# A change to a kernel

A Trainium2 kernel in raw Bass. Each change is traced through the code before it is run; then its result is given, and at the end why.

## The inputs

The reference program's inputs, by name, type and shape:

~~~text
x: float32 [8, 128, 256]
ctx_2048: float32 [8, 128, 256]
L0_attn_Wq: float32 [256, 256]
L0_attn_Wk: float32 [256, 256]
L0_attn_Wv: float32 [256, 256]
L0_attn_Wo: float32 [256, 256]
L0_xattn_ssm_kernel: float32 [16, 256]
L0_xattn_D: float32 [16]
L0_ffn_gate_W_packed: int32 [2048, 128]
L0_ffn_gate_scales: float32 [2048, 8]
L0_ffn_up_W_packed: int32 [2048, 128]
L0_ffn_up_scales: float32 [2048, 8]
L0_ffn_down_W_packed: int32 [256, 1024]
L0_ffn_down_scales: float32 [256, 64]
~~~

## The kernel

This version passes the check below. Parts that the changes do not touch are left out, as marked.

~~~python
from contextlib import ExitStack
import concourse.bass as bass
from concourse import mybir
F32, F16, BF16, I32 = mybir.dt.float32, mybir.dt.float16, mybir.dt.bfloat16, mybir.dt.int32
F8, U8 = mybir.dt.float8e4, mybir.dt.uint8
ACT = mybir.ActivationFunctionType
ALU = mybir.AluOpType
AX = mybir.AxisListType
P = 128
B = 8
D = 256
CHUNKS = D // P
H = 16
DH = D // H
HD = 8
NPAIR = 5
NUNIQ = 36
NSLOT = 8
DIAG = 11
YROW = 52
MLP = 2048
STEPS = MLP // D
UNITS = STEPS * 4
RW = 4
HALF = 512
EPS = 1e-5
SCALE = 1.0 / 128 ** 0.5
NEG = -1.0e30
W_GAIN = 16.0
MAX_GAIN = 8.0
DECODE_GAIN = 2.0 ** 6 * W_GAIN
UP_SCALE = 1.0 / W_GAIN
def build(nc, x_d, ctx_d, wqkv_d, wo_d, ker_d, skip_d, gu_scale_d, down_scale_d, codes_d, out_d):
    scr = nc.dram_tensor("qk_scratch", (2, 2, 2, DH, H, HALF), F16, kind="Internal").ap()
    kscr = nc.dram_tensor("kscr", (H, 384, 2), F16, kind="Internal").ap()
    ctx = ExitStack()
    with ctx:
        def sb(name, shape, dt=F32):
            return ctx.enter_context(nc.sbuf_tensor(name, shape, dt))
        def sem(name):
            return ctx.enter_context(nc.semaphore(name))
        def view(ap, dims, offset=0):
            return bass.AP(ap.tensor, ap.offset + offset, [list(ap.ap[0])] + [list(d) for d in dims])
        X = sb("X", [P, B, D])
        XN = sb("XN", [P, B, D])
        xTh = sb("xTh", [P, CHUNKS, B * P], F16)
        xTl = sb("xTl", [P, CHUNKS, B * P], F16)
        w16 = sb("w16", [P, 2, CHUNKS, 3, D], F16)
        wqkvh, wqkvl = w16[:, 0], w16[:, 1]
        W32 = w16[:, :, :, :, :].rearrange("p a b c d -> p (a b c d)").bitcast(F32).rearrange("p (n w) -> p n w", n=2)
        wo = sb("wo", [P, CHUNKS, D])
        Ys = sb("Ys", [P, H, 2, B, YROW])
        arena = sb("arena", [P, 9728])
        kx = arena[:, 0:3072].rearrange("p (m b h i) -> p m b h i", m=2, b=B, h=H)
        KVR = 4
        KV = arena[:, 3072:5632].bitcast(F16).rearrange("p (r m s n) -> p r m s n", r=KVR, m=2, s=2)
        T = arena[:, 5632:9728].bitcast(F16).rearrange("p (h l s) -> p h l s", h=H, s=2)
        KPR = 2
        kvp = sb("kvp", [P, KPR, 2, 320])
        taps = sb("taps", [H, 384])
        taps16 = sb("taps16", [H, 384, 2], F16)
        Z = arena[:, 0:4096].rearrange("p (r n) -> p r n", r=2)
        spare = XN[:, :, :].rearrange("p b d -> p (b d)")
        xh32 = xTh[:, :, :].rearrange("p c t -> p (c t)").bitcast(F32)
        xl32 = xTl[:, :, :].rearrange("p c t -> p (c t)").bitcast(F32)
        SOON = 2
        def codes(j):
            return (spare[:, 0:768] if j < SOON else arena[:, 5632 + 768 * (j % 2):6400 + 768 * (j % 2)]).bitcast(I32)
        def scales(j):
            return spare[:, 768:1536] if j < SOON else arena[:, 7168 + 768 * (j % 2):7936 + 768 * (j % 2)]
        def bits(j):
            return (xh32[:, 0:384] if j < SOON else arena[:, 8704:9088]).bitcast(I32)
        def bits2(j):
            return (xl32[:, 0:768] if j < SOON else arena[:, 4608:5376]).bitcast(I32)
# ... lines 75 to 80 left out
        QK = sb("QK", [P, 2, 2, H // 2, HALF], F16)
        late = QK[:, 0].rearrange("p a b c -> p (a b c)").bitcast(F32)
        VR = 4
        val = late[:, 0:2048].rearrange("p (r t) -> p r t", r=VR)
        IR = 4
# ... lines 86 to 88 left out
        PR = 4
        PT = sb("PT", [P, PR, 4, P])
# ... lines 91 to 102 left out
        R = sb("R", [P, 2, 2 * H, HD])
# ... lines 104 to 123 left out
        psum = ctx.enter_context(nc.psum_tensor("bank", [P, 8, 512], F32))
# ... lines 125 to 129 left out
        s_toep = [sem(f"s_toep{g}") for g in range(2)]
# ... lines 131 to 146 left out
        s_kscr = sem("s_kscr")
        s_kv = [sem("s_kv0"), sem("s_kv1")]
        s_kvh = sem("s_kvh")
        s_kvl = [sem("s_kvl0"), sem("s_kvl1")]
        s_y, s_ys = [sem(f"s_y{c}") for c in range(2)], [sem(f"s_ys{c}") for c in range(2)]
# ... lines 152 to 174 left out
        s_ilv = sem("s_ilv")
        s_fin, s_out = sem("s_fin"), sem("s_out")
        block = ctx.enter_context(nc.Block())
        CONV_EARLY = 8
        EARLY = 4
        DECODE_AHEAD = 7
        WARM = (13, 2, 1)
        ORDER = ([(j, n, g) for g in range(2) for j in range(EARLY) for n in range(2)]
                 + [(j, n, g) for j in range(EARLY, STEPS) for n in range(2) for g in range(2)])
        last_of = {j: u for u, (j, _, _) in enumerate(ORDER)}
        def late_decode(u, at):
            j, rest = divmod(u - at + DECODE_AHEAD, 4)
            return [j] if rest == 0 and EARLY <= j < STEPS else []
        def lo_done(u):
            return (s_ilv, u + 1) if u < 2 * EARLY - 1 else (s_il, u - 2 * EARLY + 2)
        def conv_bank(h, lc):
            return bank[2 + (2 * h + lc) % 4] if h < CONV_EARLY else bank[6 + lc]
        def head_group(g):
            return g % 2, [4 * (g // 2) + j for j in range(4)]
        def load_codes(q, j):
            r = j % 2
            if j == 0:
                q.wait_ge(s_xt, 4)
            if j == SOON:
                for lc in range(2):
                    q.wait_ge(s_y[lc], H)
            before = j - 1 if j < SOON else j - 2
            if before >= 0:
                q.wait_ge(s_w32, 2 * (before + 1))
            q.dma_start(codes(j), codes_d[j]).then_inc(s_code[r], 16)
            q.dma_start(scales(j)[:, 0:512], bass.AP(
                gu_scale_d.tensor, gu_scale_d.offset + j * 8 * 512,
                [[512, 8], [0, 16], [1, 512]])).then_inc(s_code[r], 16)
            q.dma_start(scales(j)[:, 512:768], bass.AP(
                down_scale_d.tensor, down_scale_d.offset + j * 8 * D,
                [[D, 8], [0, 16], [1, D]])).then_inc(s_code[r], 16)
        @block.sync
        def _(sp):
            def load_x(pr, n):
                sp.dma_start(X[:, 2 * pr:2 * pr + 2 * n, :],
                             x_d[2 * pr:2 * pr + 2 * n].rearrange("b t d -> t b d")).then_inc(s_x[pr], 16)
            def load_w(w):
                sp.dma_start(wqkv32[:, :, w, :],
                             wqkv_d[w].rearrange("(c p) n -> p c n", p=P)).then_inc(s_w[w], 16)
            def load_ctx(m):
                sp.dma_start(kx[:, m], ctx_d[m]).then_inc(s_ctx[m], 16)
            def load_skip():
                sp.dma_start(taps[:, :], ker_d).then_inc(s_skip, 16)
                sp.dma_start(skip[:, :], bass.AP(skip_d.tensor, skip_d.offset,
                                                 [[1, H], [1, 1]])).then_inc(s_skip, 16)
            def store_taps():
                sp.wait_ge(s_tap, 3)
                sp.dma_start(kscr, taps16[:, :, :]).then_inc(s_kscr, 16)
            def load_toeplitz(g):
                sp.wait_ge(s_kscr, 16)
                sp.dma_start(T[:, 8 * g:8 * g + 8, :, :].rearrange("p h l s -> p h (l s)"),
                             bass.AP(kscr.tensor, kscr.offset + 2 + 8 * g * 768,
                                     [[2, P], [768, 8], [1, 2 * D]])).then_inc(s_toep[g], 16)
            def load_wo():
                sp.dma_start(wo[:, :, :], wo_d.rearrange("(c p) n -> p c n", p=P)).then_inc(s_w[3], 16)
            def fill_minus():
                sp.wait_ge(s_const, 2)
                for g in range(2):
                    for par in range(2):
                        sp.dma_start(QK[64 * par + 48:64 * par + 50, g, 1],
                                     view(minus, [[0, H // 2], [1, HALF]])).then_inc(s_minus, 16)
            def store_qk(g, k, m):
                sp.wait_ge(s_qkl, 4 * g + 2 * k + m + 1)
                for part in range(2):
                    sp.dma_start(scr[g, k, part, :, 8 * m:8 * m + 8],
                                 nat[g][k][:, m, part, :]).then_inc(s_scr[2 * g + k], 16)
            def pack_qk(g, k):
                sp.wait_ge(s_scr[2 * g + k], 64)
                for par in range(2):
                    for first, parts, row in ((0, 2, 0), (0, 1, 32)) if k == 0 else ((0, 1, 0), (0, 2, 16)):
                        src = scr[g, k, first:first + parts, :, par::2].rearrange("s d h t -> (s d) h t")
                        rows = 64 * par + row
                        sp.dma_start(QK[rows:rows + 16 * parts, g, k, :, :],
                                     src).then_inc(s_pack[g][k], 16)
            def max_rows(b):
                sp.wait_ge(s_mt, b + 1)
                for par in range(2):
                    rows = 64 * par + 48
                    sp.dma_start(QK[rows:rows + 2, b // 4, 0, :, P * (b % 4):P * (b % 4) + P],
                                 mT[H * par:H * par + H, b % 2, :]).then_inc(s_rows[b % 2], 16)
            def early_codes(j):
                load_codes(sp, j)
# ... lines 262 to 295 left out
            early_codes(3)
            max_rows(5)
            max_rows(6)
            max_rows(7)
            for j in range(EARLY, STEPS):
                load_codes(sp, j)
            for b in range(0, B, 2):
                sp.wait_ge(s_fin, b + 2)
                sp.dma_start(out_d[b:b + 2].rearrange("b t d -> t b d"), XN[:, b:b + 2, :]).then_inc(s_out, 16)
            sp.wait_ge(s_out, 16 * B // 2)
        @block.gpsimd
        def _(pool):
            g_ = nc.gpsimd
            z = [0]
            def own(ins):
                z[0] += 1
                ins.then_inc(s_zero, 1)
                pool.wait_ge(s_zero, z[0])
            own(g_.memset(ident[:, :], 0.0))
            g_.affine_select(out=ident[:, :], in_=ident[:, :], compare_op=ALU.not_equal, fill=1.0, base=0,
# ... lines 316 to 319 left out
            def rstds(ln, n0, n):
                if ln == 0:
                    own(g_.tensor_scalar(veps[:, n0:n0 + n], mv[:, n0:n0 + n, 1], EPS, None, ALU.add))
                    g_.tensor_tensor(rstd[:, n0:n0 + n], veps[:, n0:n0 + n], nhalf[:, n0:n0 + n],
                                     ALU.pow).then_inc(s_rstd[ln], n)
                else:
                    own(g_.tensor_tensor(rstd[:, n0:n0 + n], veps[:, n0:n0 + n], nhalf[:, n0:n0 + n], ALU.pow))
                    g_.tensor_scalar(shift[:, n0:n0 + 1], mv[:, n0:n0 + 1, 0], rstd[:, n0:n0 + 1], -1.0,
                                     ALU.mult, ALU.mult).then_inc(s_rstd[ln], 1)
            def rstd_x(n0, n):
                pool.wait_ge(s_mv[0], n0 + n)
                rstds(0, n0, n)
            def make_ones():
                g_.memset(vaug[:, :, :, DH:DH + 1], 1.0).then_inc(s_const, 1)
# ... lines 334 to 338 left out
            for m, keep, base in ((above, ALU.is_ge, 0), (below, ALU.is_ge, -1)):
                sign = 1 if m is above else -1
                own(g_.memset(m[:, :], 0.0))
                for rows in half:
                    own(g_.affine_select(out=m[rows, :], in_=m[rows, :], compare_op=keep, fill=NEG, base=base,
                                         pattern=[[-sign, 65]], channel_multiplier=sign))
            own(g_.memset(identb[:, :], 0.0))
            g_.affine_select(out=identb[:, :], in_=identb[:, :], compare_op=ALU.not_equal, fill=1.0, base=0,
                             pattern=[[-1, P]], channel_multiplier=1).then_inc(s_const, 1)
            def products(h):
                m = 1
                if h >= KPR:
                    pool.wait_ge(s_kvl[1], h - KPR + 1)
                a = kx[:, m, :, h, :]
                g_.tensor_tensor(
                    view(kvp[:, h % KPR, m, :], [[40, B], [8, NPAIR], [1, HD]]),
                    view(a, [[12 * H, B], [0, NPAIR], [1, HD]]),
                    view(a, [[12 * H, B], [1, NPAIR], [1, HD]]), ALU.mult).then_inc(s_kv[1], 1)
            def kv_lo(h):
                pool.wait_ge(s_kvh, h + 1)
                g_.tensor_tensor(KV[:, h % KVR, 1, 1, :], kvp[:, h % KPR, 1, :], KV[:, h % KVR, 1, 0, :],
                                 ALU.subtract).then_inc(s_kvl[1], 1)
            pool.wait_ge(s_ctx[1], 16)
            for h in range(KPR):
                products(h)
            own(g_.memset(later[:, :], 1.0))
# ... lines 365 to 372 left out
            def max_pieces(b):
                r = b % 2
                pool.wait_ge(s_mhi, b + 1)
                hi = view(mp[:, r], [[16, 2], [4, 2], [1, 4]])
                lo = view(mp[:, r], [[16, 2], [4, 2], [1, 4]], 8)
                by_half = [[4, 2], [8, 2], [1, 4]]
                g_.tensor_tensor(lo, view(ms[:, r], by_half), hi, ALU.subtract).then_inc(s_mch, 1)
            def conv_products(b, lc):
                r = b % 2
                if lc == 0:
                    pool.wait_ge(s_qx, b + 1)
                    if b >= 2:
                        pool.wait_ge(s_r, 2 * (b - 1))
                if b == 0:
                    pool.wait_ge(s_wrap, 8)
                rows, convolved, q = 1024 * lc, YROW * (B * lc + b), 16 * H * lc
                every = [2 * B * YROW, H]
                g_.tensor_tensor(view(Z[:, r], [[64, H], [1, NPAIR], [NSLOT, HD]], rows),
                                 view(Ys[:, 0, 0], [every, [DIAG, NPAIR], [1, HD]], convolved),
                                 view(qx[:, r], [[16, H], [1, NPAIR], [1, HD]], q), ALU.mult).then_inc(s_z, 1)
                g_.tensor_tensor(view(Z[:, r], [[64, H], [1, 3], [NSLOT, HD]], rows + NPAIR),
                                 view(Ys[:, 0, 0], [every, [DIAG - 1, 3], [1, HD]], convolved + DIAG - 1),
                                 view(qx[:, r], [[16, H], [-1, 3], [1, HD]], q + 7), ALU.mult).then_inc(s_z, 1)
            def decode_scale(j, nib):
                if nib == 0:
                    pool.wait_ge(s_bits, 5 * j + 5)
                    pool.wait_ge(s_code[j % 2], 48 * (j // 2 + 1))
                    if j == 0:
                        pool.wait_ge(s_v, B)
                    else:
                        pool.wait_ge(s_ffl, j)
                g_.tensor_tensor(W32[:, nib, :], bits(j)[:, 192 * nib:192 * nib + 192].bitcast(F8),
                                 scales(j), ALU.mult).then_inc(s_w32, 1)
            def act_lo(u):
                pool.wait_ge(s_ih, u + 1)
                if u >= IR:
                    pool.wait_ge(s_down, u - IR + 1)
                g_.tensor_tensor(il[:, u % IR], val[:, u % VR], ih[:, u % IR], ALU.subtract).then_inc(s_il, 1)
            def rstd_cross(b):
                pool.wait_ge(s_veps[1], b + 1)
                rstds(1, b, 1)
            def rstd_ffn(b):
                pool.wait_ge(s_veps[2], b + 1)
                rstds(2, b, 1)
            kv_lo(0)
            products(2)
            kv_lo(1)
            products(3)
            kv_lo(2)
            products(4)
            kv_lo(3)
            products(5)
            kv_lo(4)
            products(6)
            kv_lo(5)
            products(7)
            kv_lo(6)
            products(8)
            kv_lo(7)
            products(9)
            kv_lo(8)
            products(10)
            kv_lo(9)
            products(11)
            kv_lo(10)
            products(12)
            max_pieces(0)
            kv_lo(11)
            products(13)
# ... lines 442 to 500 left out
        def _(sc):
            s_ = nc.scalar
            def weight_hi(w):
                sc.wait_ge(s_w[w], 16)
                s_.activation(wqkvh[:, :, w, :], wqkv32[:, :, w, :], ACT.Copy).then_inc(s_wh, 1)
            def x_hi(pr):
                sc.wait_ge(s_xt, pr + 1)
                s_.activation(xTh[:, :, 256 * pr:256 * pr + 256].rearrange("p c (b t) -> p b c t", b=2),
                              bank[pr % 2][:, :].rearrange("p (b c t) -> p b c t", b=2, c=2),
                              ACT.Copy).then_inc(s_xth, 1)
            def q_hi(g, n):
                sc.wait_ge(s_qk, 4 * g + n + 1)
                s_.activation(nat[g][n // 2][:, n % 2, 0, :], bank[2 + n][:, :],
                              ACT.Copy).then_inc(s_qkh, 1)
            def v_out(b):
                sc.wait_ge(s_v, b + 1)
                s_.activation(vaug[:, b, :, 0:DH],
                              bank[6 + b % 2][:, 0:D].rearrange("p (h d) -> p h d", h=H),
                              ACT.Copy).then_inc(s_vs, 1)
            def kv_hi(h):
                for m in range(2):
                    sc.wait_ge(s_kv[m], h + 1)
                    if h >= KVR:
                        sc.wait_ge(s_y[m], h - KVR + 1)
                s_.activation(KV[:, h % KVR, :, 0, :], kvp[:, h % KPR, :, :], ACT.Copy).then_inc(s_kvh, 1)
            def conv_out(h, lc):
                sc.wait_ge(s_y[lc], h + 1)
                s_.activation(view(Ys[:, h, lc], [[YROW, B], [DIAG, NPAIR], [1, HD]]),
                              conv_bank(h, lc)[:, 0:320].rearrange("p (b d m) -> p b d m", b=B, d=NPAIR),
                              ACT.Copy).then_inc(s_ys[lc], 1)
            def wrap_round(g):
                for lc in range(2):
                    sc.wait_ge(s_ys[lc], 4 * g + 4)
                rows = Ys[:, 4 * g, 0]
                every = [YROW, 4 * 2 * B]
                s_.activation(view(rows, [every, [1, 4]], 4 * DIAG + 4), view(rows, [every, [1, 4]], 4 * DIAG),
                              ACT.Copy).then_inc(s_wrap, 1)
                s_.activation(view(rows, [every, [DIAG, 3], [1, 3]], HD),
                              view(rows, [every, [DIAG, 3], [1, 3]], DIAG + 5), ACT.Copy).then_inc(s_wrap, 1)
            def max_hi(b):
                sc.wait_ge(s_ms, b + 1)
                if b >= 2:
                    sc.wait_ge(s_mpt, b - 1)
                s_.activation(view(mp[:, b % 2], [[16, 2], [4, 2], [1, 4]]),
                              view(ms[:, b % 2], [[4, 2], [8, 2], [1, 4]]), ACT.Copy).then_inc(s_mhi, 1)
                exp_max(b)
            def exp_max(b):
                sc.wait_ge(s_ms, b + 1)
                if b >= 4:
                    sc.wait_ge(s_och, 4 * (b - 4) + 1)
                s_.activation(em[:, b % 4, :], ms[:, b % 2], ACT.Exp, scale=-SCALE * MAX_GAIN).then_inc(s_em, 1)
            def probs(b, p):
                n = 2 * b + p
                sc.wait_ge(s_stt, n + 1)
                if n >= 2:
                    sc.wait_ge(s_pv, 2 * (n - 1))
                s_.activation(PT[:, 2 * (n % 2):2 * (n % 2) + 2].rearrange("p g h t -> p g (h t)"), psum[:, 2:4, :],
                              ACT.Exp, scale=SCALE).then_inc(s_exp, 1)
            def pv_out(b):
                sc.wait_ge(s_pv, 4 * b + 4)
                if b >= 2:
                    sc.wait_ge(s_tok, b - 1)
                else:
                    sc.wait_ge(s_scr[3], 64)
                s_.activation(pvs[:, b % 2, :], bank[4 + b % 2][:, :], ACT.Copy).then_inc(s_pvs, 1)
            def w_hi_step(j):
                sc.wait_ge(s_w32, 2 * (j + 1))
                if j == 0:
                    for n in range(3):
                        sc.wait_ge(s_scr[n], 64)
                if j == 2:
                    sc.wait_ge(s_wl, 3)
                if j >= RW:
                    sc.wait_ge(s_down, last_of[j - RW] + 1)
                s_.activation(Wh[j % RW], W32[:, :, :], ACT.Copy, scale=DECODE_GAIN).then_inc(s_ffh, 1)
            def act_hi(u):
                sc.wait_ge(s_act, u + 1)
                if u >= IR:
                    sc.wait_ge(s_down, u - IR + 1)
                s_.activation(ih[:, u % IR], val[:, u % VR], ACT.Copy).then_inc(s_ih, 1)
            def gate_gelu(u):
                if u == 0:
                    sc.wait_ge(s_s, 2 * B)
                    sc.wait_ge(s_stt, 2 * B)
                sc.wait_ge(s_g, u + 1)
                if u >= VR:
                    sc.wait_ge(*lo_done(u - VR))
                s_.activation(val[:, u % VR], bank[2 * (u % 2)][:, :], ACT.Gelu_apprx_tanh,
                              scale=1.0 / W_GAIN).then_inc(s_gel, 1)
            def ln_eps(ln, b):
                sc.wait_ge(s_mv[ln], b + 1)
                s_.activation(veps[:, b:b + 1], mv[:, b, 1:2], ACT.Identity, bias=eps[:, 0:1]).then_inc(s_veps[ln], 1)
            def ln_apply(ln, b):
                sc.wait_ge(s_x1 if ln == 1 else s_x2, b + 1)
                sc.wait_ge(s_rstd[ln], b + 1)
                if ln == 1 and b == 0:
                    sc.wait_ge(s_w32, 2 * SOON)
                s_.activation(XN[:, b, :], X[:, b, :], ACT.Identity, bias=shift[:, b:b + 1],
                              scale=rstd[:, b:b + 1]).then_inc(s_xn[ln], 1)
            def take_heads(b):
                sc.wait_ge(s_ot, b + 1)
                if b >= 2:
                    sc.wait_ge(s_proj, b - 1)
                s_.activation(oT[:, b % 2], bank[7][:, 0:D].rearrange("p (c t) -> p c t", c=2),
                              ACT.Copy).then_inc(s_ott, 1)
            def take_out(b):
                sc.wait_ge(s_proj, b + 1)
                s_.activation(X[:, b, :], bank[7][:, 0:D], ACT.Copy).then_inc(s_x1, 1)
            def take_max(b):
                sc.wait_ge(s_mpt, b + 1)
                if b >= 2:
                    sc.wait_ge(s_rows[b % 2], 32 * (b // 2))
                s_.activation(mT[:, b % 2, :], bank[7][0:2 * H, 0:P],
                              ACT.Copy).then_inc(s_mt, 1)
            def take_query(b):
                sc.wait_ge(s_qt, b + 1)
                if b >= 2:
                    sc.wait_ge(s_z, 4 * (b - 2) + 4)
                s_.activation(view(qx[:, b % 2], [[16, 2 * H], [HD, 2], [1, HD]]),
                              view(bank[6][:, :], [[HD, 2 * H], [0, 2], [1, HD]]),
                              ACT.Copy).then_inc(s_qx, 1)
            def take_ffn(b):
                sc.wait_ge(s_yt, b + 1)
                s_.activation(xTh[:, :, P * b:P * b + P],
                              bank[7][:, 0:D].rearrange("p (c t) -> p c t", c=2),
                              ACT.Copy).then_inc(s_yth, 1)
            def decode_hi(j):
                w_hi_step(j)
# ... lines 629 to 633 left out
            q_hi(0, 0)
            q_hi(0, 1)
            q_hi(0, 2)
            x_hi(2)
            x_hi(3)
            v_out(0)
            kv_hi(0)
            q_hi(0, 3)
            q_hi(1, 0)
            kv_hi(1)
            q_hi(1, 1)
            kv_hi(2)
            v_out(1)
            q_hi(1, 2)
            q_hi(1, 3)
            v_out(2)
            kv_hi(3)
            v_out(3)
            v_out(4)
            conv_out(0, 0)
            kv_hi(4)
            conv_out(0, 1)
            conv_out(1, 0)
            kv_hi(5)
            conv_out(1, 1)
            conv_out(2, 0)
            kv_hi(6)
            v_out(5)
            conv_out(2, 1)
            kv_hi(7)
            conv_out(3, 0)
            conv_out(3, 1)
            wrap_round(0)
            conv_out(4, 0)
            kv_hi(8)
            conv_out(4, 1)
            v_out(6)
            conv_out(5, 0)
            v_out(7)
            conv_out(5, 1)
            kv_hi(9)
            conv_out(6, 0)
            conv_out(6, 1)
            conv_out(7, 0)
            kv_hi(10)
            conv_out(7, 1)
            wrap_round(1)
            max_hi(0)
            conv_out(8, 0)
            conv_out(8, 1)
            kv_hi(11)
            take_max(0)
            kv_hi(12)
            conv_out(9, 0)
            conv_out(9, 1)
# ... lines 689 to 826 left out
            for u in range(2 * EARLY, UNITS):
                gate_gelu(u)
                act_hi(u - 1)
                for j in late_decode(u, 3):
                    w_hi_step(j)
            act_hi(UNITS - 1)
        @block.vector
        def _(ve):
            v_ = nc.vector
            def ln_stats(ln, b):
                v_.bn_stats(out=stats[:, b, :], in_=X[:, b, :]).then_inc(s_st[ln], 1)
                ve.wait_ge(s_st[ln], b + 1)
                v_.bn_aggr(out=mv[:, b, :], in_=stats[:, b, :]).then_inc(s_mv[ln], 1)
            def stats_x(b):
                if b in (0, 2, 4):
                    ve.wait_ge(s_x[b // 2], 16)
                ln_stats(0, b)
            def apply_x(b):
                ln_apply(0, b, 2 * (b // 2) + 2 if b < 4 else B)
            def ln_apply(ln, b, n):
                ve.wait_ge(s_rstd[ln], n)
                v_.tensor_scalar(XN[:, b, :], X[:, b, :], mv[:, b, 0:1], rstd[:, b:b + 1],
                                 ALU.subtract, ALU.mult).then_inc(s_xn[ln], 1)
            def x_lo(pr):
                ve.wait_ge(s_xth, pr + 1)
                v_.tensor_tensor(xTl[:, :, 256 * pr:256 * pr + 256].rearrange("p c (b t) -> p b c t", b=2),
                                 bank[pr % 2][:, :].rearrange("p (b c t) -> p b c t", b=2, c=2),
                                 xTh[:, :, 256 * pr:256 * pr + 256].rearrange("p c (b t) -> p b c t", b=2),
                                 ALU.subtract).then_inc(s_xtl, 1)
            def weight_lo(w):
                ve.wait_ge(s_wh, w + 1)
                v_.tensor_tensor(wqkvl[:, :, w, :], wqkv32[:, :, w, :], wqkvh[:, :, w, :],
                                 ALU.subtract).then_inc(s_wl, 1)
            def q_lo(g, n):
                ve.wait_ge(s_qkh, 4 * g + n + 1)
                v_.tensor_tensor(nat[g][n // 2][:, n % 2, 1, :], bank[2 + n][:, :],
                                 nat[g][n // 2][:, n % 2, 0, :], ALU.subtract).then_inc(s_qkl, 1)
            def products(h):
                if h == 0:
                    ve.wait_ge(s_ctx[0], 16)
                if h >= KPR:
                    ve.wait_ge(s_kvl[0], h - KPR + 1)
                a = kx[:, 0, :, h, :]
                v_.tensor_tensor(view(kvp[:, h % KPR, 0, :], [[40, B], [8, NPAIR], [1, HD]]),
                                 view(a, [[12 * H, B], [0, NPAIR], [1, HD]]),
                                 view(a, [[12 * H, B], [1, NPAIR], [1, HD]]), ALU.mult).then_inc(s_kv[0], 1)
            def kv_lo(h):
                ve.wait_ge(s_kvh, h + 1)
                v_.tensor_tensor(KV[:, h % KVR, 0, 1, :], kvp[:, h % KPR, 0, :], KV[:, h % KVR, 0, 0, :],
                                 ALU.subtract).then_inc(s_kvl[0], 1)
            def split_taps():
                ve.wait_ge(s_skip, 32)
                v_.tensor_tensor(taps[:, 128:129], taps[:, 128:129], skip[:, :], ALU.add).then_inc(s_tap, 1)
                ve.wait_ge(s_tap, 1)
                v_.tensor_copy(out=taps16[:, :, 0], in_=taps[:, :]).then_inc(s_tap, 1)
                ve.wait_ge(s_tap, 2)
                v_.tensor_tensor(taps16[:, :, 1], taps[:, :], taps16[:, :, 0], ALU.subtract).then_inc(s_tap, 1)
            def pair_max(b, p):
                n = 2 * b + p
                if p == 0 and b >= 2:
                    ve.wait_ge(s_mch, b - 1)
                ve.wait_ge(s_s, n + 1)
                v_.tensor_reduce(mx[:, b % 2, 8 * p:8 * p + 8],
                                 psum[:, 0:2, :].rearrange("p g (h t) -> p (g h) t", h=4),
                                 AX.X, ALU.max).then_inc(s_max, 1)
                if p == 1:
                    ve.wait_ge(s_max, n + 1)
                    if b == 0:
                        ve.wait_ge(s_const, 6)
                    if b >= 2:
                        ve.wait_ge(s_em, b - 1)
                    v_.tensor_scalar(ms[:, b % 2], mx[:, b % 2], guard[:, 0:1], 1.0 / MAX_GAIN,
                                     ALU.max, ALU.mult).then_inc(s_ms, 1)
# ... lines 900 to 927 left out
            def codes_join(j):
                t = bits2(j)
                v_.tensor_scalar(t[:, 0:192], t[:, 192:384], 4, None,
                                 ALU.logical_shift_left).then_inc(s_bits, 1)
                ve.wait_ge(s_bits, 5 * j + 4)
                if j >= 1:
                    ve.wait_ge(s_w32, 2 * j)
                v_.scalar_tensor_tensor(out=bits(j), in0=t[:, 0:384], scalar=-0x7F7F7F80, in1=t[:, 384:768],
                                        op0=ALU.bitwise_and, op1=ALU.bitwise_or).then_inc(s_bits, 1)
            def w_lo(j):
                ve.wait_ge(s_ffh, j + 1)
                v_.scalar_tensor_tensor(out=Wl[j % RW].rearrange("p a b -> p (a b)"),
                                        in0=W32[:, :, :].rearrange("p a b -> p (a b)"), scalar=DECODE_GAIN,
                                        in1=Wh[j % RW].rearrange("p a b -> p (a b)"),
                                        op0=ALU.mult, op1=ALU.subtract).then_inc(s_ffl, 1)
            def sum_slots(b, half):
                ve.wait_ge(s_z, 4 * b + 2 * half + 2)
                if half == 0 and b >= 2:
                    ve.wait_ge(s_rt, b - 1)
                v_.tensor_reduce(R[:, b % 2, H * half:H * half + H],
                                 view(Z[:, b % 2], [[NSLOT, H * HD], [1, NSLOT]], 1024 * half),
                                 AX.X, ALU.add).then_inc(s_r, 1)
            def gate_up(u):
                ve.wait_ge(s_gel, u + 1)
                ve.wait_ge(s_u, u + 1)
                v_.scalar_tensor_tensor(out=val[:, u % VR], in0=bank[2 * (u % 2) + 1][:, :], scalar=UP_SCALE,
                                        in1=val[:, u % VR], op0=ALU.mult, op1=ALU.mult).then_inc(s_act, 1)
            def act_lo(u):
                ve.wait_ge(s_ih, u + 1)
                if u >= IR:
                    ve.wait_ge(s_down, u - IR + 1)
                v_.tensor_tensor(il[:, u % IR], val[:, u % VR], ih[:, u % IR], ALU.subtract).then_inc(s_ilv, 1)
            def stats_ffn(b):
                ve.wait_ge(s_rt, b + 1)
                v_.tensor_tensor(X[:, b, :], X[:, b, :], bank[6][:, 0:D], ALU.add).then_inc(s_x2, 1)
                ve.wait_ge(s_x2, b + 1)
                ln_stats(2, b)
            def stats_cross(b):
                ve.wait_ge(s_x1, b + 1)
                ln_stats(1, b)
            def ffn_lo(b):
                ve.wait_ge(s_yth, b + 1)
                v_.tensor_tensor(xTl[:, :, P * b:P * b + P],
                                 bank[7][:, 0:D].rearrange("p (c t) -> p c t", c=2),
                                 xTh[:, :, P * b:P * b + P], ALU.subtract).then_inc(s_ytl, 1)
            def decode_codes(j):
                codes_split(j)
                codes_join(j)
# ... lines 976 to 997 left out
            apply_x(6)
            apply_x(7)
            q_lo(0, 1)
            x_lo(2)
            x_lo(3)
            q_lo(0, 2)
            kv_lo(0)
            products(1)
            q_lo(0, 3)
            products(2)
            kv_lo(1)
            q_lo(1, 0)
            q_lo(1, 1)
            kv_lo(2)
            q_lo(1, 2)
            products(3)
            q_lo(1, 3)
            products(4)
            kv_lo(3)
            products(5)
            kv_lo(4)
            products(6)
            kv_lo(5)
            products(7)
            kv_lo(6)
            products(8)
            kv_lo(7)
            products(9)
            kv_lo(8)
            pair_max(0, 0)
            products(10)
            kv_lo(9)
            pair_max(0, 1)
            products(11)
            pair_max(1, 0)
            kv_lo(10)
            products(12)
            kv_lo(11)
# ... lines 1036 to 1137 left out
            for b in range(B):
                if b in (0, 4, 6):
                    ve.wait_ge(s_down, UNITS - 1 + b // 4 + b // 6)
                v_.scalar_tensor_tensor(out=XN[:, b, :], in0=bank[4 + b // 2][:, D * (b % 2):D * (b % 2) + D],
                                        scalar=1.0 / W_GAIN, in1=X[:, b, :],
                                        op0=ALU.mult, op1=ALU.add).then_inc(s_fin, 1)
        @block.tensor
        def _(pe):
# ... lines 1146 to 1148 left out
            def keep_busy(n):
                for i in range(n):
                    mmul(bank[6 + i % 2][:, 256:256 + P], ident[:, :], ident[:, :], start=True, stop=True)
            def transpose_x(pr):
                if pr < 2:
                    keep_busy(WARM[pr])
                for b in (2 * pr, 2 * pr + 1):
                    pe.wait_ge(s_xn[0], b + 1)
                    if pr >= 2 and b % 2 == 0:
                        pe.wait_ge(s_xtl, pr - 1)
                    for c in range(2):
                        last = t_.transpose(bank[pr % 2][:, 256 * (b % 2) + P * c:256 * (b % 2) + P * c + P],
                                            XN[:, b, P * c:P * c + P], ident[:, :])
                last.then_inc(s_xt, 1)
            def three(out, ah, al, bh, bl, chunks):
                n = 0
                for c in chunks:
                    for a, w in ((ah, bh), (ah, bl), (al, bh)):
                        ins = mmul(out, a(c), w(c), start=(n == 0), stop=(n == 3 * len(chunks) - 1))
                        n += 1
                return ins
            def project_qk(n, t0, t1):
                k, m = n // 2, n % 2
                return three(bank[2 + n][:, t0 % HALF:t0 % HALF + t1 - t0],
                             lambda c: wqkvh[:, c, k, P * m:P * m + P], lambda c: wqkvl[:, c, k, P * m:P * m + P],
                             lambda c: xTh[:, c, t0:t1], lambda c: xTl[:, c, t0:t1], range(2))
            def qk_pair(n, pr):
                if pr == 0:
                    if n == 0:
                        keep_busy(WARM[2])
                    pe.wait_ge(s_xtl, 1)
                    pe.wait_ge(s_wl, n // 2 + 1)
                    project_qk(n, 0, 256)
                else:
                    pe.wait_ge(s_xtl, 2)
                    project_qk(n, 256, 512).then_inc(s_qk, 1)
            def qk_half(n):
                pe.wait_ge(s_xtl, 4)
                pe.wait_ge(s_qkl, n + 1)
                project_qk(n, HALF, 2 * HALF).then_inc(s_qk, 1)
            def project_v(b):
                pe.wait_ge(s_xtl, b // 2 + 1)
                if b == 0:
                    pe.wait_ge(s_wl, 3)
                if b >= 2:
                    pe.wait_ge(s_vs, b - 1)
                three(bank[6 + b % 2][:, 0:D],
                      lambda c: xTh[:, c, P * b:P * b + P], lambda c: xTl[:, c, P * b:P * b + P],
                      lambda c: wqkvh[:, c, 2, :], lambda c: wqkvl[:, c, 2, :], range(2)).then_inc(s_v, 1)
            reader = {6: (s_vs, B), 7: (s_vs, B)}
            def take(n, last_reader, count):
                pe.wait_ge(*reader[n])
                reader[n] = (last_reader, count)
            def convolve(h, lc):
                if h == 0 and lc == 0:
                    pe.wait_ge(s_qkl, 8)
                if h >= CONV_EARLY:
                    take(6 + lc, s_ys[lc], h + 1)
                elif h >= 2:
                    pe.wait_ge(s_ys[lc], h - 1)
                out = view(conv_bank(h, lc)[:, 0:320], [[40, B], [1, NUNIQ]])
                def kv(m, r):
                    return view(KV[:, h % KVR, m, r, :], [[40, B], [1, NUNIQ]])
                if lc == 0:
                    if h % 8 == 0:
                        pe.wait_ge(s_toep[h // 8], 16)
                    pe.wait_ge(s_kvl[0], h + 1)
                    for n, (s, r) in enumerate(((0, 0), (1, 0), (0, 1))):
                        last = mmul(out, T[:, h, 0:P, s], kv(0, r), start=(n == 0), stop=(n == 2))
                    last.then_inc(s_y[0], 1)
                else:
                    pe.wait_ge(s_kvl[0], h + 1)
                    for n, (s, r) in enumerate(((0, 0), (1, 0), (0, 1))):
                        mmul(out, T[:, h, P:2 * P, s], kv(0, r), start=(n == 0), stop=False)
                    pe.wait_ge(s_kvl[1], h + 1)
                    for n, (s, r) in enumerate(((0, 0), (1, 0), (0, 1))):
                        last = mmul(out, T[:, h, 0:P, s], kv(1, r), start=False, stop=(n == 2))
                    last.then_inc(s_y[1], 1)
            half = [slice(0, 64), slice(64, P)]
            def fill_masked(banks, transposed):
                dark, first = (half[1], 0) if transposed else (half[0], 64)
                for par in range(2):
                    rows = half[par]
                    mmul(view(banks[par][dark, :], [[P, 4], [1, 64]], first), identb[rows, rows],
                         view(above[rows, :], [[0, 4], [0, 64]], 64), start=True, stop=True, skip_group_check=True)
            def quadrants(banks, transposed, rows_used, b, p):
                mine, other = (1, 0) if transposed else (0, 1)
                batch = P * (b % 4)
                for j in range(4):
# ... lines 1238 to 1254 left out
            def scores(b, p):
                n = 2 * b + p
                if n == 0:
                    pe.wait_ge(s_xtl, 4)
                    pe.wait_ge(s_const, 4)
                    fill_masked(bank[0:2], False)
                else:
                    pe.wait_ge(s_max, n)
                quadrants(bank[0:2], False, 48, b, p).then_inc(s_s, 1)
            def scores_t(b, p):
                n = 2 * b + p
                if n == 0:
                    for lc in range(2):
                        pe.wait_ge(s_ys[lc], CONV_EARLY)
                    pe.wait_ge(s_minus, 64)
                    fill_masked(bank[2:4], True)
                else:
                    pe.wait_ge(s_exp, n)
                quadrants(bank[2:4], True, 50, b, p).then_inc(s_stt, 1)
            def attend(b, g):
                n = 4 * b + g
# ... lines 1276 to 1286 left out
            def gate_and_up(u):
# ... lines 1288 to 1294 left out
                for w, (out, signal) in enumerate(((bank[2 * (u % 2)], s_g), (bank[2 * (u % 2) + 1], s_u))):
                    if u >= 2:
                        pe.wait_ge(s_gel if w == 0 else s_act, u - 1)
                    col = slice(256 * w + P * nib, 256 * w + P * nib + P)
                    three(out[:, :],
# ... lines 1300 to 1326 left out
            def row_scores(b, p):
                if p == 0 and b % 4 == 0:
                    for k in range(2):
                        pe.wait_ge(s_pack[b // 4][k], 64)
                scores(b, p)
            def key_scores(b, p):
                if p == 0:
                    pe.wait_ge(s_rows[b % 2], 32 * (b // 2 + 1))
                scores_t(b, p)
            def add_cross(b):
                take(6, s_x2, b + 1)
                pe.wait_ge(s_r, 2 * b + 2)
                for c in range(2):
                    last = t_.transpose(bank[6][:, P * c:P * c + P],
                                        R[:, b % 2, H * c:H * c + H, :].rearrange("p h i -> p (h i)"), ident[:, :])
                last.then_inc(s_rt, 1)
            def turn_heads(b):
                take(7, s_ott, b + 1)
                pe.wait_ge(s_och, 4 * b + 4)
                for c in range(2):
                    last = t_.transpose(bank[7][:, P * c:P * c + P], o_sb[:, b % 2, P * c:P * c + P],
                                        ident[:, :])
                last.then_inc(s_ot, 1)
            def turn_max(b):
                take(7, s_mt, b + 1)
                pe.wait_ge(s_mch, b + 1)
                mmul(bank[7][0:2 * H, 0:P], mp[:, b % 2, :], identh[:, :], start=True, stop=True).then_inc(s_mpt, 1)
            def turn_query(b):
                take(6, s_qx, b + 1)
                pe.wait_ge(s_xn[1], b + 1)
                for c in range(2):
                    last = t_.transpose(bank[6][:, P * c:P * c + P], XN[:, b, P * c:P * c + P], ident[:, :])
                last.then_inc(s_qt, 1)
            def turn_values(b):
                pe.wait_ge(s_pvs, b + 1)
                for g in range(4):
                    last = t_.transpose(bank[4 + b % 2][:, P * g:P * g + P], pvs[:, b % 2, P * g:P * g + P],
                                        ident[:, :])
                last.then_inc(s_tok, 1)
                take(6, s_och, 4 * b + 1)
                mmul(bank[6][:, 0:272], later[:, :], vaug[:, b, :, :],
                     start=True, stop=True).then_inc(s_suf, 1)
            def project_out(b):
                take(7, s_x1, b + 1)
                pe.wait_ge(s_ott, b + 1)
                if b == 0:
                    pe.wait_ge(s_w[3], 16)
                mmul(bank[7][:, 0:D], ident[:, :], X[:, b, :], start=True, stop=False)
                for c in range(2):
                    last = mmul(bank[7][:, 0:D], oT[:, b % 2, c, :], wo[:, c, :], start=False, stop=(c == 1))
                last.then_inc(s_proj, 1)
            def turn_ffn(b):
                take(7, s_ytl, b + 1)
                pe.wait_ge(s_xn[2], b + 1)
                for c in range(2):
                    last = t_.transpose(bank[7][:, P * c:P * c + P], XN[:, b, c::2], ident[:, :])
                last.then_inc(s_yt, 1)
# ... lines 1384 to 1578 left out
def kernel(x, ctx_2048, L0_attn_Wq, L0_attn_Wk, L0_attn_Wv, L0_attn_Wo, L0_xattn_ssm_kernel, L0_xattn_D,
# ... lines 1580 to 1584 left out
    def arr(a):
        return np.asarray(a)
    def regroup(a, axis):
        a = arr(a)
        a = np.moveaxis(a, axis, 0)
        a = a.reshape(2, 4, 2, DH, D).transpose(0, 2, 1, 3, 4).reshape(D, D)
        return np.moveaxis(a, 0, axis)
    keys = arr(ctx_2048).transpose(2, 0, 1).reshape(2, P, B, H, HD)[:, ::-1]
    keys = np.concatenate([keys, keys[..., :4]], axis=-1)
    def dims_first(a):
        return arr(a).reshape(D, 2, H // 2, DH).transpose(0, 1, 3, 2).reshape(D, D)
# ... lines 1596 to 1599 left out
    def by_step(rows):
        k = rows.shape[1]
        return rows.reshape(STEPS, P, 2, k).transpose(0, 3, 2, 1).reshape(STEPS, k, 2 * P)
# ... lines 1603 to 1611 left out
    for name, a in named:
        a = np.ascontiguousarray(a)
        arrays[f"in_{name}"] = a
        args.append(nc.dram_tensor(f"in_{name}", a.shape, mybir.dt.from_np(a.dtype), kind="ExternalInput").ap())
    out = nc.dram_tensor("out", (B, P, D), F32, kind="ExternalOutput").ap()
# ... lines 1617 to 1620 left out
~~~

## The check

Each version is built for the chip and then run in the instruction-level simulator with its race detector on. The run must end, and the outputs must be finite and agree with the reference within bounds. A version can fail by a data race, a semaphore race, a deadlock, NaN or inf, wrong values, a read of memory that it has not written, or a refusal by the build. The simulator fills memory that was never written with NaN and refuses most reads of bytes that still belong to an earlier tile.

## Change 1, to the kernel above

~~~diff
--- before.py
+++ after.py
@@ -15,6 +15,7 @@
 HD = 8
 NPAIR = 5
 NUNIQ = 36
+WIDE = 10
 NSLOT = 8
 DIAG = 11
 YROW = 52
@@ -32,7 +33,7 @@
 UP_SCALE = 1.0 / W_GAIN
 def build(nc, x_d, ctx_d, wqkv_d, wo_d, ker_d, skip_d, gu_scale_d, down_scale_d, codes_d, out_d):
     scr = nc.dram_tensor("qk_scratch", (2, 2, 2, DH, H, HALF), F16, kind="Internal").ap()
-    kscr = nc.dram_tensor("kscr", (H, 384, 2), F16, kind="Internal").ap()
+    kscr = nc.dram_tensor("kscr", (H, 384), F32, kind="Internal").ap()
     ctx = ExitStack()
     with ctx:
         def sb(name, shape, dt=F32):
@@ -55,6 +56,8 @@
         KVR = 4
         KV = arena[:, 3072:5632].bitcast(F16).rearrange("p (r m s n) -> p r m s n", r=KVR, m=2, s=2)
         T = arena[:, 5632:9728].bitcast(F16).rearrange("p (h l s) -> p h l s", h=H, s=2)
+        T32 = arena[:, 5632:9728].rearrange("p (h l) -> p h l", h=H)
+        KV32 = arena[:, 3072:5632].rearrange("p (r m n) -> p r m n", r=KVR, m=2)
         KPR = 2
         kvp = sb("kvp", [P, KPR, 2, 320])
         taps = sb("taps", [H, 384])
@@ -187,6 +190,8 @@
             return [j] if rest == 0 and EARLY <= j < STEPS else []
         def lo_done(u):
             return (s_ilv, u + 1) if u < 2 * EARLY - 1 else (s_il, u - 2 * EARLY + 2)
+        def prod(h, m):
+            return KV32[:, h % KVR, m, :] if h < WIDE else kvp[:, h % KPR, m, :]
         def conv_bank(h, lc):
             return bank[2 + (2 * h + lc) % 4] if h < CONV_EARLY else bank[6 + lc]
         def head_group(g):
@@ -224,12 +229,13 @@
                                                  [[1, H], [1, 1]])).then_inc(s_skip, 16)
             def store_taps():
                 sp.wait_ge(s_tap, 3)
-                sp.dma_start(kscr, taps16[:, :, :]).then_inc(s_kscr, 16)
+                sp.dma_start(kscr[WIDE:H], taps16[WIDE:H, :, :].rearrange("h l s -> h (l s)").bitcast(F32)).then_inc(s_kscr, 16)
+                sp.dma_start(kscr[0:WIDE], taps[0:WIDE, :]).then_inc(s_kscr, 16)
             def load_toeplitz(g):
-                sp.wait_ge(s_kscr, 16)
-                sp.dma_start(T[:, 8 * g:8 * g + 8, :, :].rearrange("p h l s -> p h (l s)"),
-                             bass.AP(kscr.tensor, kscr.offset + 2 + 8 * g * 768,
-                                     [[2, P], [768, 8], [1, 2 * D]])).then_inc(s_toep[g], 16)
+                sp.wait_ge(s_kscr, 32)
+                sp.dma_start(T32[:, 8 * g:8 * g + 8, :],
+                             bass.AP(kscr.tensor, kscr.offset + 1 + 8 * g * 384,
+                                     [[1, P], [384, 8], [1, D]])).then_inc(s_toep[g], 16)
             def load_wo():
                 sp.dma_start(wo[:, :, :], wo_d.rearrange("(c p) n -> p c n", p=P)).then_inc(s_w[3], 16)
             def fill_minus():
@@ -299,10 +305,10 @@
             max_rows(7)
             for j in range(EARLY, STEPS):
                 load_codes(sp, j)
-            for b in range(0, B, 2):
-                sp.wait_ge(s_fin, b + 2)
-                sp.dma_start(out_d[b:b + 2].rearrange("b t d -> t b d"), XN[:, b:b + 2, :]).then_inc(s_out, 16)
-            sp.wait_ge(s_out, 16 * B // 2)
+            for b, n in ((0, 2), (2, 2), (4, 2), (6, 1)):
+                sp.wait_ge(s_fin, b + n)
+                sp.dma_start(out_d[b:b + n].rearrange("b t d -> t b d"), XN[:, b:b + n, :]).then_inc(s_out, 16)
+            sp.wait_ge(s_out, 16 * 5)
         @block.gpsimd
         def _(pool):
             g_ = nc.gpsimd
@@ -347,15 +353,17 @@
                              pattern=[[-1, P]], channel_multiplier=1).then_inc(s_const, 1)
             def products(h):
                 m = 1
-                if h >= KPR:
-                    pool.wait_ge(s_kvl[1], h - KPR + 1)
+                if h >= KPR + WIDE:
+                    pool.wait_ge(s_kvl[1], h - KPR - WIDE + 1)
+                elif KVR <= h < WIDE:
+                    pool.wait_ge(s_y[1], h - KVR + 1)
                 a = kx[:, m, :, h, :]
                 g_.tensor_tensor(
-                    view(kvp[:, h % KPR, m, :], [[40, B], [8, NPAIR], [1, HD]]),
+                    view(prod(h, m), [[40, B], [8, NPAIR], [1, HD]]),
                     view(a, [[12 * H, B], [0, NPAIR], [1, HD]]),
                     view(a, [[12 * H, B], [1, NPAIR], [1, HD]]), ALU.mult).then_inc(s_kv[1], 1)
             def kv_lo(h):
-                pool.wait_ge(s_kvh, h + 1)
+                pool.wait_ge(s_kvh, h - WIDE + 1)
                 g_.tensor_tensor(KV[:, h % KVR, 1, 1, :], kvp[:, h % KPR, 1, :], KV[:, h % KVR, 1, 0, :],
                                  ALU.subtract).then_inc(s_kvl[1], 1)
             pool.wait_ge(s_ctx[1], 16)
@@ -414,25 +422,15 @@
             def rstd_ffn(b):
                 pool.wait_ge(s_veps[2], b + 1)
                 rstds(2, b, 1)
-            kv_lo(0)
             products(2)
-            kv_lo(1)
             products(3)
-            kv_lo(2)
             products(4)
-            kv_lo(3)
             products(5)
-            kv_lo(4)
             products(6)
-            kv_lo(5)
             products(7)
-            kv_lo(6)
             products(8)
-            kv_lo(7)
             products(9)
-            kv_lo(8)
             products(10)
-            kv_lo(9)
             products(11)
             kv_lo(10)
             products(12)
@@ -637,41 +635,31 @@
             x_hi(2)
             x_hi(3)
             v_out(0)
-            kv_hi(0)
             q_hi(0, 3)
             q_hi(1, 0)
-            kv_hi(1)
             q_hi(1, 1)
-            kv_hi(2)
             v_out(1)
             q_hi(1, 2)
             q_hi(1, 3)
             v_out(2)
-            kv_hi(3)
             v_out(3)
             v_out(4)
             conv_out(0, 0)
-            kv_hi(4)
             conv_out(0, 1)
             conv_out(1, 0)
-            kv_hi(5)
             conv_out(1, 1)
             conv_out(2, 0)
-            kv_hi(6)
             v_out(5)
             conv_out(2, 1)
-            kv_hi(7)
             conv_out(3, 0)
             conv_out(3, 1)
             wrap_round(0)
             conv_out(4, 0)
-            kv_hi(8)
             conv_out(4, 1)
             v_out(6)
             conv_out(5, 0)
             v_out(7)
             conv_out(5, 1)
-            kv_hi(9)
             conv_out(6, 0)
             conv_out(6, 1)
             conv_out(7, 0)
@@ -830,6 +818,8 @@
                 for j in late_decode(u, 3):
                     w_hi_step(j)
             act_hi(UNITS - 1)
+            sc.wait_ge(s_fin, B)
+            sc.dma_start(out_d[B - 1], XN[:, B - 1, :]).then_inc(s_out, 16)
         @block.vector
         def _(ve):
             v_ = nc.vector
@@ -864,14 +854,17 @@
             def products(h):
                 if h == 0:
                     ve.wait_ge(s_ctx[0], 16)
-                if h >= KPR:
-                    ve.wait_ge(s_kvl[0], h - KPR + 1)
+                if h >= KPR + WIDE:
+                    ve.wait_ge(s_kvl[0], h - KPR - WIDE + 1)
+                elif KVR <= h < WIDE:
+                    for lc in range(2):
+                        ve.wait_ge(s_y[lc], h - KVR + 1)
                 a = kx[:, 0, :, h, :]
-                v_.tensor_tensor(view(kvp[:, h % KPR, 0, :], [[40, B], [8, NPAIR], [1, HD]]),
+                v_.tensor_tensor(view(prod(h, 0), [[40, B], [8, NPAIR], [1, HD]]),
                                  view(a, [[12 * H, B], [0, NPAIR], [1, HD]]),
                                  view(a, [[12 * H, B], [1, NPAIR], [1, HD]]), ALU.mult).then_inc(s_kv[0], 1)
             def kv_lo(h):
-                ve.wait_ge(s_kvh, h + 1)
+                ve.wait_ge(s_kvh, h - WIDE + 1)
                 v_.tensor_tensor(KV[:, h % KVR, 0, 1, :], kvp[:, h % KPR, 0, :], KV[:, h % KVR, 0, 0, :],
                                  ALU.subtract).then_inc(s_kvl[0], 1)
             def split_taps():
@@ -1001,32 +994,22 @@
             x_lo(2)
             x_lo(3)
             q_lo(0, 2)
-            kv_lo(0)
             products(1)
             q_lo(0, 3)
             products(2)
-            kv_lo(1)
             q_lo(1, 0)
             q_lo(1, 1)
-            kv_lo(2)
             q_lo(1, 2)
             products(3)
             q_lo(1, 3)
             products(4)
-            kv_lo(3)
             products(5)
-            kv_lo(4)
             products(6)
-            kv_lo(5)
             products(7)
-            kv_lo(6)
             products(8)
-            kv_lo(7)
             products(9)
-            kv_lo(8)
             pair_max(0, 0)
             products(10)
-            kv_lo(9)
             pair_max(0, 1)
             products(11)
             pair_max(1, 0)
@@ -1209,18 +1192,28 @@
                 out = view(conv_bank(h, lc)[:, 0:320], [[40, B], [1, NUNIQ]])
                 def kv(m, r):
                     return view(KV[:, h % KVR, m, r, :], [[40, B], [1, NUNIQ]])
+                def wide(m):
+                    return view(prod(h, m), [[40, B], [1, NUNIQ]])
+                if lc == 0 and h % 8 == 0:
+                    pe.wait_ge(s_toep[h // 8], 16)
+                if h < WIDE:
+                    pe.wait_ge(s_kv[0], h + 1)
+                    if lc == 0:
+                        mmul(out, T32[:, h, 0:P], wide(0), start=True, stop=True).then_inc(s_y[0], 1)
+                    else:
+                        mmul(out, T32[:, h, P:2 * P], wide(0), start=True, stop=False)
+                        pe.wait_ge(s_kv[1], h + 1)
+                        mmul(out, T32[:, h, 0:P], wide(1), start=False, stop=True).then_inc(s_y[1], 1)
+                    return
+                pe.wait_ge(s_kvl[0], h - WIDE + 1)
                 if lc == 0:
-                    if h % 8 == 0:
-                        pe.wait_ge(s_toep[h // 8], 16)
-                    pe.wait_ge(s_kvl[0], h + 1)
                     for n, (s, r) in enumerate(((0, 0), (1, 0), (0, 1))):
                         last = mmul(out, T[:, h, 0:P, s], kv(0, r), start=(n == 0), stop=(n == 2))
                     last.then_inc(s_y[0], 1)
                 else:
-                    pe.wait_ge(s_kvl[0], h + 1)
                     for n, (s, r) in enumerate(((0, 0), (1, 0), (0, 1))):
                         mmul(out, T[:, h, P:2 * P, s], kv(0, r), start=(n == 0), stop=False)
-                    pe.wait_ge(s_kvl[1], h + 1)
+                    pe.wait_ge(s_kvl[1], h - WIDE + 1)
                     for n, (s, r) in enumerate(((0, 0), (1, 0), (0, 1))):
                         last = mmul(out, T[:, h, 0:P, s], kv(1, r), start=False, stop=(n == 2))
                     last.then_inc(s_y[1], 1)
~~~

### Trace

1. The hunks, in order:
 - `WIDE = 10` is added.
 - `kscr` becomes (16, 384) F32.
 - `T32` and `KV32` are F32 views of the T and KV parts of `arena`.
 - `prod(h, m)` selects a `KV32` slot for h < 10, else `kvp`.
 - `store_taps` becomes two DMAs, and `load_toeplitz` waits for 32 and moves F32.
 - The output goes out as 2, 2, 2, 1 batches from SP and one from ScalarE; the last wait is 80.
 - GpSimd and VectorE `products` get new waits and targets, and `kv_lo` new waits.
 - `kv_lo(0..9)` and `kv_hi(0..9)` are removed from GpSimd, VectorE and ScalarE.
 - `convolve` gets an F32 path for h < 10 and shifted counts above.

2. Do the views cover the right bytes? KV is 2560 F32 words: 4 slots × 2 × 2 × 320 F16. One (r, m) block is 640 F16, or 320 words. `KV32` gives 2560 / 8 = 320 words, so the blocks coincide. T is 4096 words for 16 heads: 256 words each, equal to 256 taps × 2 F16. `T32[:, h]` covers the same 256 words.

3. Does the Toeplitz load keep its addresses? Old: offset 2 + 8g·768 in F16, steps 2, 768, 1, count 512. New: offset 1 + 8g·384 in F32, steps 1, 384, 1, count 256. The bytes match. The largest column is 1 + 127 + 255 = 383, inside the row.
 Rows 0 to 9 receive `taps` in F32. Rows 10 to 15 receive pairs `taps16[h, l, 0]`, `taps16[h, l, 1]` as one word, so `T[:, h, l, s]` still finds its halves for h ≥ 10. The bitcast operand is [6, 768] F16, contiguous, giving [6, 384] F32. Both stores follow `sp.wait_ge(s_tap, 3)`, after the skip is added to `taps`. Both DMAs raise `s_kscr` to 32 in total, and the load waits for the full 32, so a partial count cannot satisfy it. Group 1 mixes both kinds, but every row is written.

4. Are the first trips of `products` safe? h = 0..3 write slots 0..3 with no wait for the slot; within the printed uses, no earlier access of 3072:5632 appears. Lines 75 to 80 and others that could alias are left out, `wqkv32` among the names not shown; this cannot be tested.
 h = 4 on VectorE waits for `s_y[0]` ≥ 1 and `s_y[1]` ≥ 1. Slot 0, m = 0 was read by `convolve(0, 0)` and `convolve(0, 1)`, and both counts cover them. GpSimd writes m = 1, read only by lc = 1, and waits for `s_y[1]` ≥ 1. h = 9 waits for 6, freeing slot 1 from head 5. The overwritten readers are all waited for.

5. Is the switch at h = 10 safe? `products(10)` and `products(11)` go to `kvp` slots 0 and 1. Neither branch waits, and these are the first writes to `kvp`. `products(12)` waits for `s_kvl` ≥ 1, which is `kv_lo(10)`, the first increment now; that in turn waited for `s_kvh` ≥ 1, the first `kv_hi(10)`, which read both halves of `kvp` slot 0. `products(15)` waits for 4, i.e. `kv_lo(13)`, the last reader of slot 1.
 `kv_hi(10)` writes KV slot 2. Its waits are `s_kv[m]` ≥ 11 and `s_y[m]` ≥ 7 for both m, so the F32 readers of head 6 have finished. `kv_hi(13)` writes slot 1, waits for 10, and covers head 9. The removed `kv_hi(0..9)` carried waits on `s_y` and `s_kv`; the first moved to `products`, the second to `convolve`.

6. Does `convolve` wait for its operands? For h < 10 it needs `s_kv[0]` ≥ h + 1, and the `prod(h, 1)` matmul also `s_kv[1]` ≥ h + 1. `products` writes 8 × 5 × 8 = 320 words, and the matmul reads 36 of each 40, all written. For h = 10, `s_kvl` ≥ 1; for h = 15, ≥ 6, the total. `s_toep` is still awaited at h = 0 and 8 before lc = 0, and PE issues lc = 1 later. Flags are start and stop for lc = 0, and start then accumulate for lc = 1, one group per bank. The output spans 316 columns at most, within a bank. Both operands are F32, as in `project_out`, which multiplies `ident` with `X`. No stationary load is issued apart.

7. Can VectorE now wait in a circle? `products(4)` needs `convolve(0, *)`, which needs `s_qkl` ≥ 8, `s_toep[0]` and `s_kv`. `q_lo(1, 3)` stands just before `products(4)`, so the eighth increment is already issued. `split_taps` is not among the printed calls up to `kv_lo(11)`; the old `kv_lo(4)` needed `kv_hi(4)`, which waited for `s_y` ≥ 1, so the call must stand earlier than the printed stretch. That closes this circle.

8. Does `products(9)`, before `pair_max(0, 0)`, close another? It now needs `convolve(5, 0)` and `convolve(5, 1)`. The old stretch needed `kv_lo(8)`, so only head 4, before `pair_max(0, 0)`. If PE issued `scores(0, 1)`, which waits for `s_max` ≥ 1, before `convolve(5, 1)`, PE and VectorE would block. The PE call order lies in lines left out. The old VectorE stream put `kv_lo(9)`, which needs head 5, before `pair_max(0, 1)`, which fits a PE stream with head 5 ahead of the second scores, but does not prove it. The question stays open.

9. ScalarE and GpSimd: `convolve(2..5)` need `conv_out` of heads 0 to 3, on ScalarE, whose remaining entries in that hunk wait for `s_xt`, `s_qk`, `s_v`, `s_y`, `s_ys`. GpSimd `products(9)` waits for `s_y[1]` ≥ 6 and stands before `max_pieces(0)`, which needs `max_hi(0)`, behind head 7. No circle in the printed parts.

10. Does later reuse of the arena stand? `conv_products` writes Z over words 0:4096, including KV32 slot 0 and part of slot 1. For b = 0 it waits for `s_wrap` ≥ 8, after every `conv_out` and so every `s_y`. `load_codes` for j = 2 waits for `s_y` = 16 on both. The order holds.

11. Output: SP waits for `s_fin` ≥ 2, 4, 6, 7; ScalarE waits for 8 and stores batch 7. Five DMAs × 16 = 80, matching `16 * 5`. Batches 0 to 7 are each stored once. ScalarE may issue a DMA; the Trainium skill states that SP and ACT are the HWDGE issuers.

12. Values: heads 0 to 9 use full F32 products and taps, in place of three F16 products; this does not lose accuracy.

13. Weighing: no fault is certain on the printed lines. The two open points are the PE order around `scores(0, 1)` (a deadlock) and a hidden alias on the KV words (a race). The riskiest new access is the early F32 write of `KV32`, closed by `ve.wait_ge(s_y[lc], h - KVR + 1)`. The forecast is a pass.

Verdict before the run: it passes the check (chance of passing: 77 in 100).

### Result

The version passed the check. It also gave the right result on a Trainium2 chip.

## Why change 1 passed

A near version produced NaN or inf:

~~~text
NonfiniteError: taps has 79 nan elements, 1.0286458333333333%
~~~

From that version to this one (the hunks that bear on the fault; 6 others are left out):

~~~diff
--- before.py
+++ after.py
@@ -34,5 +34,5 @@
 def build(nc, x_d, ctx_d, wqkv_d, wo_d, ker_d, skip_d, gu_scale_d, down_scale_d, codes_d, out_d):
     scr = nc.dram_tensor("qk_scratch", (2, 2, 2, DH, H, HALF), F16, kind="Internal").ap()
-    kscr = nc.dram_tensor("kscr", (H, 384, 2), F16, kind="Internal").ap()
+    kscr = nc.dram_tensor("kscr", (H, 384), F32, kind="Internal").ap()
     ctx = ExitStack()
     with ctx:
@@ -227,12 +230,11 @@
             def store_taps():
                 sp.wait_ge(s_tap, 3)
-                sp.dma_start(kscr[WIDE:H], taps16[WIDE:H, :, :]).then_inc(s_kscr, 16)
-                sp.dma_start(kscr[0:WIDE], taps[0:WIDE, :].bitcast(F16).rearrange(
-                    "p (l s) -> p l s", s=2)).then_inc(s_kscr, 16)
+                sp.dma_start(kscr[WIDE:H], taps16[WIDE:H, :, :].rearrange("h l s -> h (l s)").bitcast(F32)).then_inc(s_kscr, 16)
+                sp.dma_start(kscr[0:WIDE], taps[0:WIDE, :]).then_inc(s_kscr, 16)
             def load_toeplitz(g):
                 sp.wait_ge(s_kscr, 32)
-                sp.dma_start(T[:, 8 * g:8 * g + 8, :, :].rearrange("p h l s -> p h (l s)"),
-                             bass.AP(kscr.tensor, kscr.offset + 2 + 8 * g * 768,
-                                     [[2, P], [768, 8], [1, 2 * D]])).then_inc(s_toep[g], 16)
+                sp.dma_start(T32[:, 8 * g:8 * g + 8, :],
+                             bass.AP(kscr.tensor, kscr.offset + 1 + 8 * g * 384,
+                                     [[1, P], [384, 8], [1, D]])).then_inc(s_toep[g], 16)
             def load_wo():
                 sp.dma_start(wo[:, :, :], wo_d.rearrange("(c p) n -> p c n", p=P)).then_inc(s_w[3], 16)
~~~

The place most easily broken is the change of type on the way through `kscr`. The near version stored the F32 rows with `taps[0:WIDE, :].bitcast(F16)`, so each word was read as two F16 halves. An F32 mantissa half may hold any 16 bits, among them an F16 exponent of all ones with a nonzero fraction, which is a NaN pattern. The message fits: 10 × 384 × 2 = 7680 halves, and 79 / 7680 = 1.02864583%. The bytes would have been moved unchanged; the finite check on the operand read as F16 stopped the run, so the message reports NaN patterns in that F16 view, not taps that were NaN as F32.

The passing version declares `kscr` as `(H, 384), F32` and stores `taps[0:WIDE, :]` in its own type. The opposite view, `taps16[WIDE:H, :, :]...bitcast(F32)`, is safe: an F32 NaN or inf needs bits 14 to 7 of one half all ones, which already makes that half an F16 NaN or inf, and the taps are finite. `load_toeplitz` then moves `T32` in F32, so no later transfer reads F32 taps as F16.

The rule comes from the message and the code. The slot reuse of `KV32` is held by `ve.wait_ge(s_y[lc], h - KVR + 1)` and GpSimd's wait on `s_y[1]`.

The trace in hindsight. The forecast was right. Steps 3 to 6 carried it: addresses, slot reuse and counts recount correctly. Step 3 matched bytes but did not ask whether either view could show a NaN pattern, the fault of the near version, so the deciding type question was passed over. Step 4's hidden alias and step 8's PE order rested on left-out lines; the pass settles both for the simulated schedule: no race was reported and the run ended. Step 7's place for `split_taps` was inferred from an older wait. The passing version has no second fault named by the trace.

To carry over. When a change stores one type's bytes through a view of another type, check whether valid bits of the source can form a NaN or inf in the viewed type, in each direction separately, since a finite check reads the viewed type.
